# A change to a kernel

A Trainium2 kernel in raw Bass. Each change is traced through the code before it is run; then its result is given, and at the end why.

## The inputs

From the reference program:

~~~python
kernel_name = 'mk_macaron_d1_jaxref_r8_6b26a0'
_drawn_inputs = setup_inputs
def setup_inputs(seed: int=0):
    np.random.seed(seed)
    _w = jnp.asarray
    def _L0_attn_setup():
        import jax, jax.numpy as jnp
        import numpy as np
        HEADS = 8
        BLOCK = 32
        key = jax.random.key(seed)
        ks = jax.random.split(key, 4)
        b, n, d, f = (4, 512, 128, 128)
        x = jax.random.normal(ks[0], (b, n, d), dtype=jnp.float32)
        w_qkv = jax.random.normal(ks[1], (3 * d, d), dtype=jnp.float32) * d ** (-0.5)
        w_out = jax.random.normal(ks[2], (d, d), dtype=jnp.float32) * d ** (-0.5)
        b_out = jnp.zeros((d,), dtype=jnp.float32)
        proj = jax.random.normal(ks[3], (HEADS, d // HEADS, f), dtype=jnp.float32) * (d // HEADS) ** (-0.5)
        return {'x': x, 'w_qkv': w_qkv, 'w_out': w_out, 'b_out': b_out, 'proj': proj}
    _L0_attn_in = _L0_attn_setup()
    def _L0_ffn_setup():
        import jax, jax.numpy as jnp
        import numpy as np
        HIDDEN = 128
        INTER = 512
        key = jax.random.key(seed)
        k1, k2, k3, k4, k5 = jax.random.split(key, 5)
        hidden_states = jax.random.normal(k1, (4, 256, HIDDEN), dtype=jnp.float32)
        W1 = jax.random.normal(k2, (HIDDEN, INTER), dtype=jnp.float32) * (1.0 / np.sqrt(HIDDEN))
        b1 = jax.random.normal(k3, (INTER,), dtype=jnp.float32) * 0.02
        W2 = jax.random.normal(k4, (INTER, HIDDEN), dtype=jnp.float32) * (1.0 / np.sqrt(INTER))
        b2 = jax.random.normal(k5, (HIDDEN,), dtype=jnp.float32) * 0.02
        return {'hidden_states': hidden_states, 'W1': W1, 'b1': b1, 'W2': W2, 'b2': b2}
    _L0_ffn_in = _L0_ffn_setup()
    _d = {'L0_attn_x': _L0_attn_in['x'], 'L0_attn_w_qkv': _L0_attn_in['w_qkv'], 'L0_attn_w_out': _L0_attn_in['w_out'], 'L0_attn_b_out': _L0_attn_in['b_out'], 'L0_attn_proj': _L0_attn_in['proj'], 'L0_ffn_W1': _L0_ffn_in['W1'], 'L0_ffn_b1': _L0_ffn_in['b1'], 'L0_ffn_W2': _L0_ffn_in['W2'], 'L0_ffn_b2': _L0_ffn_in['b2']}
    _x0 = _d['L0_attn_x']
    _d['L0_attn_x'] = jax.random.normal(jax.random.fold_in(jax.random.key(seed), 1), (4, 512, 128), dtype=_x0.dtype)
    del _x0
    return _d
def setup_inputs(seed=0):
    import zlib
    import numpy as np
    out = dict(_drawn_inputs(seed))
    spreads = {'L0_attn_b_out': (0.0, 0.1)}
    factors = {'L0_attn_proj': 4.806, 'L0_ffn_b1': 5.173, 'L0_ffn_b2': 3.11}
    for name, (base, spread) in spreads.items():
        noise = np.random.default_rng([zlib.crc32(name.encode()), seed]).standard_normal(out[name].shape)
        drawn = base * np.exp(spread * noise) if base else spread * noise
        out[name] = jnp.asarray(drawn.astype(out[name].dtype))
    for name, factor in factors.items():
        out[name] = (out[name] * factor).astype(out[name].dtype)
    return out
~~~

## The kernel

This version passes the check below. Parts that the changes do not touch are left out, as marked.

~~~python
from contextlib import ExitStack
import concourse.bass as bass
from concourse import mybir
F32 = mybir.dt.float32
F32R = mybir.dt.float32r
ALU = mybir.AluOpType
ACT = mybir.ActivationFunctionType
P = 128
D = 128
INTER = 512
NI = INTER // P
HEADS = 8
HD = D // HEADS
F = 128
BLOCK = 32
CHUNK = 512
NT = CHUNK // P
NB = P // BLOCK
VW = HD + 1
ROWS = 4 * HD
GROUP = 2
NG = HEADS // GROUP
# ... lines 23 to 25 left out
def macaron_kernel(nc, x, w_qkv, w_out, b_out, proj, W1, b1, W2, b2, out):
    B, N, _ = x.shape
    NC = B * N // CHUNK
    x_chunks = x.rearrange("b n d -> (b n) d").rearrange("(c t p) d -> c p t d", p=P, t=NT)
    out_chunks = out.rearrange("b n d -> (b n) d").rearrange("(c t p) d -> c p t d", p=P, t=NT)
    with ExitStack() as ctx:
        def sb(name, shape, dt=F32):
            return ctx.enter_context(nc.sbuf_tensor(name, shape, dt))
        def sem(name):
            return ctx.enter_context(nc.semaphore(name))
        w1 = sb("w1", [P, INTER])
        w1_hi = sb("w1_hi", [P, INTER], F32R)
        w1_lo = sb("w1_lo", [P, INTER], F32R)
        w2 = sb("w2", [P, NI, D])
# ... lines 40 to 44 left out
        wout_rows = sb("wout_rows", [P, D])
        woutT = sb("woutT", [P, D])
        proj_rows = sb("proj_rows", [ROWS, HEADS, F])
        proj_round = sb("proj_round", [ROWS, HEADS, F], F32R)
        proj_packed = sb("proj_packed", [ROWS + 1, HEADS, F], F32R)
        bias_rows = sb("bias_rows", [NI + 1, D])
        bias_cols = sb("bias_cols", [P, NI + 1])
        bout_bc = sb("bout_bc", [P, D])
# ... lines 53 to 62 stand in the diff
        gap_sq = [sb(f"gap_sq{k}", [P, NT]) for k in range(3)]
        both = [sb(f"both{k}", [P, NT, 2]) for k in range(3)]
        spread = [sb(f"spread{k}", [P, NT]) for k in range(3)]
        mean = [sb(f"mean{k}", [P, NT]) for k in range(3)]
        var_eps = [sb(f"var_eps{k}", [P, NT]) for k in range(3)]
        rstd = [sb(f"rstd{k}", [P, NT]) for k in range(3)]
        xn = [sb(f"xn{k}", [P, NT, D]) for k in range(3)]
        xnT_hi = [sb(f"xnT_hi{k}", [P, CHUNK], F32R) for k in range(3)]
        xnT_lo = [sb(f"xnT_lo{k}", [P, CHUNK], F32R) for k in range(3)]
        hidden = [sb(f"hidden{k}", [P, NI, CHUNK]) for k in range(2)]
# ... lines 73 to 75 left out
        qk_packed = sb("qk_packed", [ROWS + 1, 2, HEADS, CHUNK], F32R)
        expo = sb("expo", [P, 2, 2, CHUNK])
        feat = sb("feat", [P, FEAT_BUFS, 2, CHUNK])
        scores_sb = sb("scores_sb", [P, 2, GROUP, NT, BLOCK])
        v_blocks = sb("v_blocks", [P, NT, HEADS, NB, VW])
        z = sb("z", [P, 2, HEADS // 2, NB])
        z_inv = sb("z_inv", [P, 2, HEADS // 2, NB])
# ... lines 83 to 90 stand in the diff
        stored = sem("stored")
        pool_set = sem("pool_set")
        w_act = sem("w_act")
        consts = sem("consts")
        w_turned = sem("w_turned")
        w_split = sem("w_split")
        turned = [sem(f"turned{k}") for k in range(3)]
        hidden_sum = [sem(f"hidden_sum{k}") for k in range(2)]
        y_sum = [sem(f"y_sum{k}") for k in range(2)]
        y_turned = [sem(f"y_turned{k}") for k in range(2)]
# ... lines 101 to 108 left out
        scores_out = sem("scores_out")
        xn_hi = [sem(f"xn_hi{k}") for k in range(3)]
        hidden_ready = [sem(f"hidden_ready{k}") for k in range(2)]
        y_ready = [sem(f"y_ready{k}") for k in range(2)]
        qk_hi_ready = sem("qk_hi_ready")
        v_ready = sem("v_ready")
        attnT_ready = sem("attnT_ready")
        stat_part = [sem(f"stat_part{k}") for k in range(3)]
        xn_ready = [sem(f"xn_ready{k}") for k in range(3)]
        xn_lo = [sem(f"xn_lo{k}") for k in range(3)]
        feat_ready = sem("feat_ready")
        z_part = sem("z_part")
        attn_ready = sem("attn_ready")
        x1_ready = sem("x1_ready")
        x2_ready = sem("x2_ready")
        x3_ready = sem("x3_ready")
# ... lines 125 to 145 stand in the diff
                    for r in (0, 2 * HD):
                        sp.dma_start(qk_packed[r:r + HD, s, :, :].bitcast(F32),
                                     qk_hi[:, s, :].bitcast(F32)).then_inc(qk_moved, 16)
                wait(sp, qk_lo_ready, c + 1)
                for s in range(2):
                    for r in (HD, 3 * HD):
                        sp.dma_start(qk_packed[r:r + HD, s, :, :].bitcast(F32),
                                     qk_lo[:, s, :].bitcast(F32)).then_inc(qk_moved, 16)
# ... lines 154 to 169 stand in the diff
            sp.wait_ge(stored, 16 * NC)
        @block.tensor
        def _(pe):
            def turn_normed(k, c, bank):
                for t in range(NT):
                    wait(pe, xn_ready[k], NT * c + t + 1)
                    mm = pe.transpose(bank[:, t * P:(t + 1) * P], xn[k][:, t, :], ident[:, :])
                mm.then_inc(turned[k], 1)
            def split_product(bank, w_hi, w_lo, k, tokens=slice(0, CHUNK)):
# ... lines 179 to 193 stand in the diff
                    mm = pe.transpose(bank[:, t * P:(t + 1) * P], yT[k][:, t * P:(t + 1) * P], ident[:, :])
                mm.then_inc(y_turned[k], 1)
            def qk_product(c):
                wait(pe, xn_hi[1], c + 1)
                wait(pe, xn_lo[1], c + 1)
                for s in range(2):
                    mm = split_product(wide[0][:, s, :], wqk_hi[:, s, :], wqk_lo[:, s, :], 1)
                mm.then_inc(qk_sum, 1)
            def v_product(c):
                for t in range(NT):
                    bank, tokens = wide[1][:, 0, t * D:(t + 1) * D], slice(t * P, (t + 1) * P)
                    pe.matmul(bank, xnT_hi[1][:, tokens], wv_hi[:, :], start=True, stop=False)
                    pe.matmul(bank, xnT_hi[1][:, tokens], wv_lo[:, :], start=False, stop=False)
                    mm = pe.matmul(bank, xnT_lo[1][:, tokens], wv_hi[:, :], start=False, stop=True)
                mm.then_inc(v_sum, 1)
            def feature_product(c, h):
                for s in range(2):
                    mm = pe.matmul(wide[h % 2][:, s, :], proj_packed[:, h, :], qk_packed[:, s, h, :],
                                   start=True, stop=True)
                mm.then_inc(t_sum, 1)
# ... lines 214 to 224 stand in the diff
            def mix(c, g):
                wait(pe, scores_out, NG * c + g + 1)
                for hh in range(GROUP):
# ... lines 228 to 234 stand in the diff
                mm.then_inc(mixed, 1)
            def turn_attn(c, bank):
                wait(pe, attn_ready, 2 * c + 2)
                for j in range(NB):
                    mm = pe.transpose(bank[:, j * P:(j + 1) * P],
                                      attn[:, j, :, :].rearrange("p h d -> p (h d)"), ident[:, :])
                mm.then_inc(attn_turned, 1)
            def out_product(c, bank):
                wait(pe, attnT_ready, c + 1)
                for t in range(NT):
                    mm = pe.matmul(bank[:, t * D:(t + 1) * D],
# ... lines 246 to 371 stand in the diff
                wait(act, turned[k], c + 1)
                nc.scalar.copy(xnT_hi[k][:, :], bank).then_inc(xn_hi[k], 1)
            def relu(k, c, i, bank):
                wait(act, hidden_sum[k], NI * c + i + 1)
                nc.scalar.activation(hidden[k][:, i, :], bank, ACT.Relu,
                                     bias=bias_cols[:, i:i + 1]).then_inc(hidden_ready[k], 1)
            def y_out(k, c, bank):
                wait(act, y_sum[k], c + 1)
                nc.scalar.activation(yT[k][:, :], bank, ACT.Identity, bias=bias_cols[:, NI:NI + 1],
                                     scale=0.5).then_inc(y_ready[k], 1)
            def exp(c, h):
                wait(act, t_sum, HEADS * c + h + 1)
                wait(act, feat_ready, HEADS * c + h - 1)
                nc.scalar.activation(expo[:, h % 2, :, :], wide[h % 2][:, :, :], ACT.Exp,
                                     bias=minus_one[:, 0:1]).then_inc(exp_done, 1)
            def scores_copy(c, g):
# ... lines 388 to 394 stand in the diff
                nc.scalar.copy(qk_hi[:, :, :], wide[0][:, :, :]).then_inc(qk_hi_ready, 1)
            def v_copy(c):
                wait(act, v_sum, c + 1)
                wait(act, mixed, NG * c)
                for j in range(NB):
# ... lines 400 to 468 stand in the diff
                base = 4 * c
                for t in range(NT):
                    bn = nc.vector.bn_stats(stats[k][:, t, :], src[:, t, :])
                bn.then_inc(stat_part[k], 1)
                even, odd = stats[k][:, :, 0:3], stats[k][:, :, 3:6]
# ... lines 474 to 479 left out
                nc.vector.tensor_scalar(spread[k][:, :], both[k][:, :, 1], 1.0 / D, EPS, ALU.mult, ALU.add).then_inc(stat_part[k], 1)
# ... lines 481 to 483 left out
            def norm_apply(k, c, src):
                wait(dve, rstd_ready[k], c + 1)
                for t in range(NT):
                    nc.vector.tensor_scalar(xn[k][:, t, :], src[:, t, :], mean[k][:, t:t + 1],
                                            rstd[k][:, t:t + 1], ALU.subtract, ALU.mult).then_inc(xn_ready[k], 1)
            def normed_lo(k, c, bank):
                wait(dve, xn_hi[k], c + 1)
                nc.vector.tensor_tensor(xnT_lo[k][:, :], bank, xnT_hi[k][:, :].bitcast(F32),
                                        ALU.subtract).then_inc(xn_lo[k], 1)
            def feature(c, h):
                wait(dve, exp_done, HEADS * c + h + 1)
                wait(dve, scored, HEADS * c + h + 1 - FEAT_BUFS if h >= FEAT_BUFS else HEADS * c)
                nc.vector.scalar_tensor_tensor(
                    out=feat[:, h % FEAT_BUFS, :, :], in0=expo[:, h % 2, :, :], scalar=1.0,
# ... lines 498 to 504 stand in the diff
                wait(dve, z_part, 4 * c + 2 * half + 1)
                nc.vector.reciprocal(z_inv[:, half, :, :], z[:, half, :, :]).then_inc(z_part, 1)
                wait(dve, z_part, 4 * c + 2 * half + 2)
                wait(dve, attn_turned, c)
                nc.vector.tensor_tensor(
                    attn[:, :, n * half:n * (half + 1), :].rearrange("p j h d -> p h j d"),
# ... lines 511 to 563 stand in the diff
                wait(dve, qk_moved, 8 * 16 * c)
# ... lines 565 to 577 stand in the diff
                nc.vector.tensor_copy(wqk_hi[:, s, :].rearrange("p (d h) -> p d h", h=HEADS),
                                      turned_w[:, s, :].rearrange("p (h d) -> p d h", h=HEADS)).then_inc(w_split, 1)
            nc.vector.tensor_copy(wv_hi[:, :], turned_w[:, 2, :]).then_inc(w_split, 1)
            dve.wait_ge(w_split, 5)
            for s in range(2):
                nc.vector.tensor_tensor(wqk_lo[:, s, :].rearrange("p (d h) -> p d h", h=HEADS),
                                        turned_w[:, s, :].rearrange("p (h d) -> p d h", h=HEADS),
                                        wqk_hi[:, s, :].rearrange("p (d h) -> p d h", h=HEADS).bitcast(F32),
                                        ALU.subtract).then_inc(w_split, 1)
            nc.vector.tensor_tensor(wv_lo[:, :], turned_w[:, 2, :], wv_hi[:, :].bitcast(F32),
                                    ALU.subtract).then_inc(w_split, 1)
            nc.vector.tensor_copy(woutT[:, :], turned_w[:, 3, :]).then_inc(w_split, 1)
            dve.wait_ge(w_loaded[W_PROJ], 16 * 4)
            nc.vector.tensor_copy(proj_round[:, :, :], proj_rows[:, :, :]).then_inc(w_split, 1)
            nc.vector.tensor_copy(proj_packed[0:2 * HD, :, :], proj_rows[0:2 * HD, :, :]).then_inc(w_split, 1)
# ... lines 593 to 613 stand in the diff
                wait(pool, stat_part[k], 4 * (c + 1))
                nc.gpsimd.tensor_tensor(rstd[k][:, :], var_eps[k][:, :], minus_half[:, :], ALU.pow).then_inc(rstd_ready[k], 1)
            def add_bout(c):
                wait(pool, x1_ready, c + 1)
                wait(pool, x2_ready, c)
# ... lines 619 to 631 stand in the diff
            pool.wait_ge(pool_set, 2)
            nc.gpsimd.affine_select(out=ident[:, :], in_=ident[:, :], compare_op=ALU.not_equal, fill=1.0,
# ... lines 634 to 648 stand in the diff
    import numpy as _np
    import concourse.bacc as _bacc
    from concourse import mybir as _mybir
    from concourse.bass_utils import run_bass_kernel_spmd as _run
# ... lines 653 to 663 left out
~~~

## The check

Each version is built for the chip and then run in the instruction-level simulator with its race detector on. The run must end, and the outputs must be finite and agree with the reference within bounds. A version can fail by a data race, a semaphore race, a deadlock, NaN or inf, wrong values, a read of memory that it has not written, or a refusal by the build. The simulator fills memory that was never written with NaN and refuses most reads of bytes that still belong to an earlier tile.

## Change 1, to the kernel above

~~~diff
--- before.py
+++ after.py
@@ -53,10 +53,11 @@
         ident = sb("ident", [P, P])
         minus_half = sb("minus_half", [P, NT])
         minus_one = sb("minus_one", [P, 1])
-        x_in = sb("x_in", [P, NT, D])
+        x_in = sb("x_in", [P, NC, NT, D])
         x1 = sb("x1", [P, NT, D])
         x1_bout = sb("x1_bout", [P, NT, D])
         x2 = sb("x2", [P, NT, D])
+        x2_kept = sb("x2_kept", [P, NT, D])
         x3 = sb("x3", [P, NT, D])
         stats = [sb(f"stats{k}", [P, NT, 6]) for k in range(3)]
         gap = [sb(f"gap{k}", [P, NT]) for k in range(3)]
@@ -83,8 +84,9 @@
         attn = sb("attn", [P, NB, HEADS, HD])
         attnT = sb("attnT", [P, NT, NB, BLOCK])
         wide = [ctx.enter_context(nc.psum_tensor(f"wide{i}", [P, 2, CHUNK], F32)) for i in range(2)]
-        S = [ctx.enter_context(nc.psum_tensor(f"S{i}", [P, CHUNK], F32))[:, :] for i in range(2)]
-        O = ctx.enter_context(nc.psum_tensor("O", [P, 2, CHUNK], F32))
+        S = ctx.enter_context(nc.psum_tensor("S", [P, CHUNK], F32))[:, :]
+        O = ctx.enter_context(nc.psum_tensor("O", [P, CHUNK], F32))[:, :]
+        X = [ctx.enter_context(nc.psum_tensor(f"X{i}", [P, CHUNK], F32))[:, :] for i in range(2)]
         w_loaded = [sem(f"w_loaded{i}") for i in range(7)]
         x_loaded = sem("x_loaded")
         qk_moved = sem("qk_moved")
@@ -125,21 +127,19 @@
         qk_lo_ready = sem("qk_lo_ready")
         rstd_ready = [sem(f"rstd_ready{k}") for k in range(3)]
         x1_bout_ready = sem("x1_bout_ready")
+        x2_kept_ready = sem("x2_kept_ready")
         W_W1, W_QKV, W_BIAS, W_W2, W_PROJ, W_OUT, W_BOUT = range(7)
         def wait(eng, semaphore, count):
             if not isinstance(count, int) or count > 0:
                 eng.wait_ge(semaphore, count)
         block = ctx.enter_context(nc.Block())
         def schedule(eng, step):
-            step(0, True, None)
+            step(0, ffn_a=False, prepare=True, ffn_b=False)
             with eng.Fori(1, NC - 1) as c:
-                step(c, True, True)
-            step(NC - 1, None, True)
+                step(c, ffn_a=True, prepare=True, ffn_b=True)
+            step(NC - 1, ffn_a=False, prepare=False, ffn_b=True)
         @block.sync
         def _(sp):
-            def load_x(c):
-                wait(sp, x1_ready, c)
-                sp.dma_start(x_in[:, :, :], x_chunks[c]).then_inc(x_loaded, 16)
             def move_qk(c):
                 wait(sp, qk_hi_ready, c + 1)
                 for s in range(2):
@@ -154,16 +154,17 @@
             def store(c):
                 wait(sp, x3_ready, c + 1)
                 sp.dma_start(out_chunks[c], x3[:, :, :]).then_inc(stored, 16)
-            def step(c, ffn_a, ffn_b):
-                if ffn_a is not None:
-                    load_x(c + 1)
+            def step(c, ffn_a, prepare, ffn_b):
+                if prepare:
                     move_qk(c + 1)
-                if ffn_b is not None:
+                if ffn_b:
                     store(c - 1)
-            load_x(0)
+            sp.dma_start(x_in[:, 0, :, :], x_chunks[0]).then_inc(x_loaded, 16)
             sp.dma_start(w1[:, :], W1).then_inc(w_loaded[W_W1], 16)
             sp.dma_start(wqkv_rows[:, :, :], w_qkv.rearrange("(s r) d -> r s d", s=3)).then_inc(w_loaded[W_QKV], 16)
             sp.dma_start(w2[:, :, :], W2.rearrange("(i p) d -> p i d", p=P)).then_inc(w_loaded[W_W2], 16)
+            for c in range(1, NC):
+                sp.dma_start(x_in[:, c, :, :], x_chunks[c]).then_inc(x_loaded, 16)
             move_qk(0)
             schedule(sp, step)
             store(NC - 1)
@@ -179,15 +180,14 @@
                 pe.matmul(bank, w_hi, xnT_hi[k][:, tokens], start=True, stop=False)
                 pe.matmul(bank, w_lo, xnT_hi[k][:, tokens], start=False, stop=False)
                 return pe.matmul(bank, w_hi, xnT_lo[k][:, tokens], start=False, stop=True)
-            def ffn_up(k, half, pair):
-                for i in range(2):
-                    cols = slice((2 * half + i) * P, (2 * half + i + 1) * P)
-                    split_product(pair[:, i, :], w1_hi[:, cols], w1_lo[:, cols], 2 * k).then_inc(hidden_sum[k], 1)
-            def ffn_down(k, c, bank):
-                for i in range(NI):
-                    wait(pe, hidden_ready[k], NI * c + i + 1)
-                    mm = pe.matmul(bank, w2[:, i, :], hidden[k][:, i, :], start=(i == 0), stop=(i == NI - 1))
-                mm.then_inc(y_sum[k], 1)
+            def ffn_up(k, i, bank):
+                cols = slice(i * P, (i + 1) * P)
+                split_product(bank, w1_hi[:, cols], w1_lo[:, cols], 2 * k).then_inc(hidden_sum[k], 1)
+            def ffn_down(k, c, i, bank):
+                wait(pe, hidden_ready[k], NI * c + i + 1)
+                mm = pe.matmul(bank, w2[:, i, :], hidden[k][:, i, :], start=(i == 0), stop=(i == NI - 1))
+                if i == NI - 1:
+                    mm.then_inc(y_sum[k], 1)
             def turn_y(k, c, bank):
                 wait(pe, y_ready[k], c + 1)
                 for t in range(NT):
@@ -214,11 +214,13 @@
             def score(c, h):
                 g = h // GROUP
                 wait(pe, feat_ready, HEADS * c + h + 1)
+                if h and h % GROUP == 0:
+                    wait(pe, scores_out, NG * c + h // GROUP)
                 for t in range(NT):
                     for j in range(NB):
                         tok = slice(t * P + j * BLOCK, t * P + (j + 1) * BLOCK)
                         col = ((h % GROUP) * NT + t) * BLOCK
-                        mm = pe.matmul(S[g % 2][j * BLOCK:(j + 1) * BLOCK, col:col + BLOCK],
+                        mm = pe.matmul(S[j * BLOCK:(j + 1) * BLOCK, col:col + BLOCK],
                                        feat[:, h % FEAT_BUFS, 1, tok], feat[:, h % FEAT_BUFS, 0, tok],
                                        start=True, stop=True)
                 mm.then_inc(scored, 1)
@@ -228,7 +230,7 @@
                     h = g * GROUP + hh
                     col = (h % (HEADS // 2)) * NB * VW
                     for t in range(NT):
-                        mm = pe.matmul(O[t * BLOCK:(t + 1) * BLOCK, h // (HEADS // 2), col:col + NB * VW],
+                        mm = pe.matmul(O[t * BLOCK:(t + 1) * BLOCK, col:col + NB * VW],
                                        scores_sb[:, g % 2, hh, t, :],
                                        v_blocks[:, t, h, :, :].rearrange("p j w -> p (j w)"),
                                        start=True, stop=True)
@@ -246,126 +248,130 @@
                                    attnT[:, t, :, :].rearrange("p j q -> p (j q)"), woutT[:, :],
                                    start=True, stop=True)
                 mm.then_inc(out_sum, 1)
-            def step(c, ffn_a, ffn_b):
-                O0, O1 = O[:, 0, :], O[:, 1, :]
+            def ffn_a_early(c):
+                wait(pe, xn_lo[0], c + 1)
+                for i in range(NI):
+                    if i >= 2:
+                        wait(pe, hidden_ready[0], NI * c + i - 1)
+                    ffn_up(0, i, X[i % 2])
+                wait(pe, hidden_ready[0], NI * c + 3)
+                for i in range(NI):
+                    ffn_down(0, c, i, X[0])
+                turn_y(0, c, X[1])
+            def step(c, ffn_a, prepare, ffn_b):
                 wait(pe, qk_moved, 8 * 16 * (c + 1))
-                wait(pe, qk_lo_ready, c + 1)
                 feature_product(c, 0)
+                if ffn_b:
+                    turn_normed(2, c - 1, X[0])
                 wait(pe, v_ready, NB * (c + 1))
                 feature_product(c, 1)
-                wait(pe, x2_ready, c)
+                if ffn_a:
+                    turn_normed(0, c + 1, X[1])
                 score(c, 0)
                 wait(pe, feat_ready, HEADS * c + 1)
                 feature_product(c, 2)
+                if ffn_a:
+                    wait(pe, xn_lo[2], c)
+                    wait(pe, xn_lo[0], c + 2)
+                    ffn_up(0, 0, X[0])
+                    ffn_up(0, 1, X[1])
                 score(c, 1)
-                if ffn_b is not None:
-                    turn_normed(2, c - 1, O1)
                 wait(pe, feat_ready, HEADS * c + 2)
                 feature_product(c, 3)
-                wait(pe, attnT_ready, c)
+                if ffn_a:
+                    wait(pe, hidden_ready[0], NI * (c + 1) + 1)
+                    ffn_up(0, 2, X[0])
+                    wait(pe, hidden_ready[0], NI * (c + 1) + 2)
+                    ffn_up(0, 3, X[1])
                 score(c, 2)
-                if ffn_a is not None:
-                    wait(pe, xn_lo[2], c)
-                    turn_normed(0, c + 1, O1)
+                wait(pe, x2_ready, c)
+                mix(c, 0)
                 wait(pe, feat_ready, HEADS * c + 3)
                 feature_product(c, 4)
+                if ffn_a:
+                    wait(pe, hidden_ready[0], NI * (c + 1) + 3)
+                    ffn_down(0, c + 1, 0, X[0])
+                    ffn_down(0, c + 1, 1, X[0])
                 score(c, 3)
-                if ffn_a is not None:
-                    wait(pe, xn_lo[0], c + 2)
-                    wait(pe, feat_ready, HEADS * c + 4)
-                    ffn_up(0, 0, wide[1])
-                mix(c, 0)
-                if ffn_a is not None:
-                    wait(pe, feat_ready, HEADS * c + 5)
-                    ffn_up(0, 1, wide[0])
-                    wait(pe, hidden_ready[0], NI * (c + 1) + 2)
-                else:
-                    wait(pe, feat_ready, HEADS * c + 4)
+                wait(pe, feat_ready, HEADS * c + 4)
                 feature_product(c, 5)
-                wait(pe, scores_out, NG * c + 1)
+                if ffn_a:
+                    ffn_down(0, c + 1, 2, X[0])
+                    ffn_down(0, c + 1, 3, X[0])
                 score(c, 4)
-                if ffn_a is not None:
-                    wait(pe, hidden_ready[0], NI * (c + 1) + 4)
-                else:
-                    wait(pe, feat_ready, HEADS * c + 5)
+                mix(c, 1)
+                wait(pe, feat_ready, HEADS * c + 5)
                 feature_product(c, 6)
+                if ffn_a:
+                    turn_y(0, c + 1, X[1])
                 score(c, 5)
-                if ffn_a is not None:
-                    ffn_down(0, c + 1, O1)
-                mix(c, 1)
+                if ffn_b:
+                    wait(pe, xn_lo[2], c)
+                    ffn_up(1, 0, X[0])
                 wait(pe, feat_ready, HEADS * c + 6)
                 feature_product(c, 7)
-                wait(pe, scores_out, NG * c + 2)
                 score(c, 6)
-                if ffn_a is not None:
-                    turn_y(0, c + 1, O1)
+                wait(pe, attn_ready, 2 * c + 1)
+                mix(c, 2)
+                if ffn_b:
+                    if ffn_a:
+                        wait(pe, x1_ready, c + 2)
+                    ffn_up(1, 1, X[1])
                 score(c, 7)
-                if ffn_a is not None:
-                    wait(pe, x1_ready, c + 2)
-                else:
-                    wait(pe, xn_lo[2], c)
-                mix(c, 2)
-                if ffn_b is not None:
-                    wait(pe, xn_lo[2], c)
+                if ffn_b:
+                    wait(pe, hidden_ready[1], NI * (c - 1) + 1)
+                    ffn_up(1, 2, X[0])
+                    wait(pe, hidden_ready[1], NI * (c - 1) + 2)
+                    ffn_up(1, 3, X[1])
+                mix(c, 3)
+                if prepare:
+                    if ffn_b:
+                        wait(pe, hidden_ready[1], NI * (c - 1) + 3)
+                    turn_normed(1, c + 1, X[0])
                     wait(pe, feat_ready, HEADS * c + 7)
-                    ffn_up(1, 0, wide[0])
+                    qk_product(c + 1)
+                if ffn_b:
+                    wait(pe, hidden_ready[1], NI * c)
+                turn_attn(c, X[1])
+                if prepare:
                     wait(pe, feat_ready, HEADS * c + 8)
-                    ffn_up(1, 1, wide[1])
-                mix(c, 3)
-                if ffn_a is not None:
-                    wait(pe, scores_out, NG * c + 3)
-                    turn_normed(1, c + 1, S[0])
-                    if ffn_b is not None:
-                        wait(pe, hidden_ready[1], NI * (c - 1) + 2)
-                    else:
-                        wait(pe, feat_ready, HEADS * c + 7)
-                    qk_product(c + 1)
-                wait(pe, scores_out, NG * c + 4)
-                turn_attn(c, S[1])
-                if ffn_b is not None:
-                    ffn_down(1, c - 1, O1)
-                out_product(c, O0)
-                if ffn_a is not None:
-                    if ffn_b is not None:
-                        wait(pe, hidden_ready[1], NI * c)
-                    else:
-                        wait(pe, feat_ready, HEADS * c + 8)
                     v_product(c + 1)
-                if ffn_b is not None:
-                    wait(pe, xn_lo[1], c + 2 if ffn_a is not None else c + 1)
-                    wait(pe, scores_out, NG * c + 3)
-                    turn_y(1, c - 1, S[0])
+                out_product(c, O)
+                if ffn_b:
+                    for i in range(NI):
+                        ffn_down(1, c - 1, i, X[0])
+                    turn_y(1, c - 1, X[1])
             pe.wait_ge(consts, 1)
-            turn_normed(0, 0, O[:, 1, :])
             pe.wait_ge(w_loaded[W_BIAS], 32)
-            pe.transpose(S[0][:, 0:NI + 1], bias_rows[:, :], ident[0:NI + 1, 0:NI + 1]).then_inc(w_turned, 1)
+            pe.transpose(S[:, 0:NI + 1], bias_rows[:, :], ident[0:NI + 1, 0:NI + 1]).then_inc(w_turned, 1)
+            turn_normed(0, 0, X[1])
             pe.wait_ge(w_loaded[W_QKV], 16)
             for s in range(3):
                 pe.transpose(wide[1][:, 0, s * D:(s + 1) * D], wqkv_rows[:, s, :], ident[:, :])
             pe.wait_ge(w_loaded[W_OUT], 16)
             pe.transpose(wide[1][:, 0, 3 * D:4 * D], wout_rows[:, :], ident[:, :]).then_inc(w_turned, 1)
             pe.wait_ge(w_split, 2)
-            pe.wait_ge(xn_lo[0], 1)
-            ffn_up(0, 0, wide[0])
+            pe.wait_ge(w_loaded[W_W2], 16)
+            ffn_a_early(0)
+            turn_normed(1, 0, X[0])
             pe.wait_ge(w_split, 9)
-            ffn_up(0, 1, wide[1])
-            pe.wait_ge(w_loaded[W_W2], 16)
-            ffn_down(0, 0, O[:, 1, :])
-            turn_y(0, 0, O[:, 0, :])
-            turn_normed(1, 0, S[0])
             qk_product(0)
             v_product(0)
-            pe.wait_ge(w_split, 14)
-            pe.wait_ge(consts, 6)
+            pe.wait_ge(x1_ready, 1)
+            turn_normed(0, 1, X[1])
+            ffn_a_early(1)
+            pe.wait_ge(w_split, 13)
+            pe.wait_ge(consts, 7)
             schedule(pe, step)
-            pe.wait_ge(y_ready[1], NC - 1)
-            turn_normed(2, NC - 1, O[:, 1, :])
+            turn_normed(2, NC - 1, X[0])
             pe.wait_ge(xn_lo[2], NC)
-            ffn_up(1, 0, wide[0])
-            ffn_up(1, 1, wide[1])
-            pe.wait_ge(x2_ready, NC)
-            ffn_down(1, NC - 1, O[:, 0, :])
-            turn_y(1, NC - 1, O[:, 1, :])
+            ffn_up(1, 0, wide[0][:, 0, :])
+            ffn_up(1, 1, wide[0][:, 1, :])
+            ffn_up(1, 2, wide[1][:, 0, :])
+            ffn_up(1, 3, wide[1][:, 1, :])
+            for i in range(NI):
+                ffn_down(1, NC - 1, i, X[0])
+            turn_y(1, NC - 1, O)
         @block.scalar
         def _(act):
             def normed_hi(k, c, bank):
@@ -388,7 +394,7 @@
                 wait(act, scored, HEADS * c + GROUP * (g + 1))
                 wait(act, mixed, NG * c + g - 1)
                 nc.scalar.copy(scores_sb[:, g % 2, :, :, :].rearrange("p h t q -> p (h t q)"),
-                               S[g % 2][:, 0:GROUP * NT * BLOCK]).then_inc(scores_out, 1)
+                               S[:, 0:GROUP * NT * BLOCK]).then_inc(scores_out, 1)
             def qk_copy(c):
                 wait(act, qk_sum, c + 1)
                 wait(act, qk_moved, 8 * 16 * c)
@@ -400,69 +406,78 @@
                     rows = slice(j * BLOCK, (j + 1) * BLOCK)
                     nc.scalar.copy(v_blocks[rows, :, :, j, 0:HD].rearrange("p t h d -> p (t h) d"),
                                    wide[1][rows, 0, :].rearrange("p (th d) -> p th d", d=HD)).then_inc(v_ready, 1)
-            def step(c, ffn_a, ffn_b):
-                exp(c, 0)
-                exp(c, 1)
-                exp(c, 2)
-                scores_copy(c, 0)
-                if ffn_b is not None:
-                    normed_hi(2, c - 1, O[:, 1, :])
-                exp(c, 3)
-                if ffn_a is not None:
-                    normed_hi(0, c + 1, O[:, 1, :])
-                exp(c, 4)
-                scores_copy(c, 1)
-                if ffn_a is not None:
-                    relu(0, c + 1, 0, wide[1][:, 0, :])
-                    relu(0, c + 1, 1, wide[1][:, 1, :])
-                    relu(0, c + 1, 2, wide[0][:, 0, :])
-                    relu(0, c + 1, 3, wide[0][:, 1, :])
-                exp(c, 5)
-                exp(c, 6)
-                scores_copy(c, 2)
-                if ffn_a is not None:
-                    y_out(0, c + 1, O[:, 1, :])
-                exp(c, 7)
-                scores_copy(c, 3)
-                if ffn_b is not None:
-                    relu(1, c - 1, 0, wide[0][:, 0, :])
-                    relu(1, c - 1, 1, wide[0][:, 1, :])
-                    relu(1, c - 1, 2, wide[1][:, 0, :])
-                    relu(1, c - 1, 3, wide[1][:, 1, :])
-                if ffn_a is not None:
-                    normed_hi(1, c + 1, S[0][:, :])
-                    qk_copy(c + 1)
+            def attn_copy(c):
                 wait(act, attn_turned, c + 1)
                 wait(act, out_sum, c)
                 nc.scalar.copy(attnT[:, :, :, :].rearrange("p t j q -> p j t q"),
-                               S[1][:, :].rearrange("p (j t q) -> p j t q", j=NB, t=NT)).then_inc(attnT_ready, 1)
-                if ffn_b is not None:
-                    y_out(1, c - 1, O[:, 1, :])
-                if ffn_a is not None:
+                               X[1].rearrange("p (j t q) -> p j t q", j=NB, t=NT)).then_inc(attnT_ready, 1)
+            def step(c, ffn_a, prepare, ffn_b):
+                exp(c, 0)
+                if ffn_b:
+                    normed_hi(2, c - 1, X[0])
+                exp(c, 1)
+                if ffn_a:
+                    normed_hi(0, c + 1, X[1])
+                exp(c, 2)
+                if ffn_a:
+                    relu(0, c + 1, 0, X[0])
+                    relu(0, c + 1, 1, X[1])
+                scores_copy(c, 0)
+                exp(c, 3)
+                if ffn_a:
+                    relu(0, c + 1, 2, X[0])
+                    relu(0, c + 1, 3, X[1])
+                exp(c, 4)
+                scores_copy(c, 1)
+                exp(c, 5)
+                if ffn_a:
+                    y_out(0, c + 1, X[0])
+                exp(c, 6)
+                scores_copy(c, 2)
+                if ffn_b:
+                    relu(1, c - 1, 0, X[0])
+                exp(c, 7)
+                if ffn_b:
+                    relu(1, c - 1, 1, X[1])
+                scores_copy(c, 3)
+                if ffn_b:
+                    relu(1, c - 1, 2, X[0])
+                    relu(1, c - 1, 3, X[1])
+                if prepare:
+                    normed_hi(1, c + 1, X[0])
+                    qk_copy(c + 1)
+                attn_copy(c)
+                if prepare:
                     v_copy(c + 1)
+                if ffn_b:
+                    y_out(1, c - 1, X[0])
             act.dma_start(bias_rows[0:NI, :], b1.rearrange("(i p) -> i p", p=P)).then_inc(w_loaded[W_BIAS], 16)
             act.dma_start(bias_rows[NI:NI + 1, :], b2.rearrange("(a d) -> a d", a=1)).then_inc(w_loaded[W_BIAS], 16)
             act.dma_start(wout_rows[:, :], w_out).then_inc(w_loaded[W_OUT], 16)
             for r in range(0, ROWS, HD):
                 act.dma_start(proj_rows[r:r + HD, :, :], proj.rearrange("h d f -> d h f")).then_inc(w_loaded[W_PROJ], 16)
             act.dma_start(bout_bc[:, :], b_out.rearrange("(a d) -> a d", a=1).broadcast_to([P, D])).then_inc(w_loaded[W_BOUT], 16)
-            normed_hi(0, 0, O[:, 1, :])
             act.wait_ge(w_turned, 1)
-            nc.scalar.copy(bias_cols[:, 0:NI], S[0][:, 0:NI])
-            nc.scalar.mul(bias_cols[:, NI:NI + 1], S[0][:, NI:NI + 1], 0.5).then_inc(w_act, 1)
+            nc.scalar.copy(bias_cols[:, 0:NI], S[:, 0:NI])
+            nc.scalar.mul(bias_cols[:, NI:NI + 1], S[:, NI:NI + 1], 0.5).then_inc(w_act, 1)
+            normed_hi(0, 0, X[1])
             act.wait_ge(w_act, 1)
             for i in range(NI):
-                relu(0, 0, i, wide[i // 2][:, i % 2, :])
-            y_out(0, 0, O[:, 1, :])
-            normed_hi(1, 0, S[0][:, :])
+                relu(0, 0, i, X[i % 2])
+            y_out(0, 0, X[0])
+            normed_hi(1, 0, X[0])
             qk_copy(0)
-            act.wait_ge(consts, 6)
+            act.wait_ge(consts, 7)
             v_copy(0)
+            normed_hi(0, 1, X[1])
+            for i in range(NI):
+                relu(0, 1, i, X[i % 2])
+            y_out(0, 1, X[0])
             schedule(act, step)
-            normed_hi(2, NC - 1, O[:, 1, :])
+            normed_hi(2, NC - 1, X[0])
             for i in range(NI):
                 relu(1, NC - 1, i, wide[i // 2][:, i % 2, :])
-            y_out(1, NC - 1, O[:, 0, :])
+            y_out(1, NC - 1, X[0])
         @block.vector
         def _(dve):
             def norm_stats(k, c, src):
@@ -498,7 +513,7 @@
                     in1=wide[h % 2][:, :, :], op0=ALU.min, op1=ALU.max).then_inc(feat_ready, 1)
             def divide(c, half):
                 n = HEADS // 2
-                sums = O[:, half, 0:n * NB * VW].rearrange("p (h j w) -> p h j w", h=n, j=NB)
+                sums = O[:, 0:n * NB * VW].rearrange("p (h j w) -> p h j w", h=n, j=NB)
                 wait(dve, mixed, NG * c + 2 * (half + 1))
                 nc.vector.tensor_scalar(z[:, half, :, :], sums[:, :, :, HD], Z_EPS, None,
                                         ALU.add).then_inc(z_part, 1)
@@ -511,53 +526,52 @@
                     sums[:, :, :, 0:HD],
                     z_inv[:, half, :, :].rearrange("p h (j a) -> p h j a", a=1).broadcast_to([P, n, NB, HD]),
                     ALU.mult).then_inc(attn_ready, 1)
-            def step(c, ffn_a, ffn_b):
-                O0, O1 = O[:, 0, :], O[:, 1, :]
+            def step(c, ffn_a, prepare, ffn_b):
+                if ffn_b:
+                    norm_apply(2, c - 1, x2)
+                if ffn_a:
+                    norm_stats(0, c + 1, x_in[:, c + 1, :, :])
                 feature(c, 0)
-                if ffn_b is not None:
-                    norm_apply(2, c - 1, x2)
+                if ffn_b:
+                    normed_lo(2, c - 1, X[0])
+                if ffn_a:
+                    norm_apply(0, c + 1, x_in[:, c + 1, :, :])
                 feature(c, 1)
-                if ffn_a is not None:
-                    wait(dve, x_loaded, 16 * (c + 2))
-                    norm_stats(0, c + 1, x_in)
-                feature(c, 2)
-                if ffn_a is not None:
-                    norm_apply(0, c + 1, x_in)
-                if ffn_b is not None:
-                    normed_lo(2, c - 1, O1)
-                feature(c, 3)
-                if ffn_a is not None:
-                    normed_lo(0, c + 1, O1)
-                feature(c, 4)
-                feature(c, 5)
+                if ffn_a:
+                    normed_lo(0, c + 1, X[1])
+                for h in range(2, 6):
+                    feature(c, h)
+                divide(c, 0)
                 feature(c, 6)
-                divide(c, 0)
+                if ffn_a:
+                    ffn_a_residual(c + 1)
+                    norm_stats(1, c + 1, x1)
                 feature(c, 7)
-                if ffn_a is not None:
-                    wait(dve, y_turned[0], c + 2)
-                    wait(dve, x1_bout_ready, c + 1)
-                    add_residual(x1, x_in, O1, x1_ready)
-                    wait(dve, x1_ready, c + 2)
-                    norm_stats(1, c + 1, x1)
+                if prepare:
                     norm_apply(1, c + 1, x1)
                 divide(c, 1)
-                if ffn_a is not None:
-                    normed_lo(1, c + 1, S[0][:, :])
+                if prepare:
+                    normed_lo(1, c + 1, X[0])
                     qk_lo_part(c + 1)
                 wait(dve, out_sum, c + 1)
                 wait(dve, x1_bout_ready, c + 1)
-                if ffn_b is not None:
-                    wait(dve, y_turned[1], c)
-                    if ffn_a is None:
-                        wait(dve, stored, 16 * (c - 1))
-                    add_residual(x3, x2, S[0], x3_ready)
-                wait(dve, x3_ready, c)
-                add_residual(x2, x1_bout, O0, x2_ready)
+                if ffn_b:
+                    wait(dve, x2_kept_ready, c)
+                add_residual(x2, x1_bout, O, x2_ready)
                 wait(dve, x2_ready, c + 1)
                 norm_stats(2, c, x2)
+                if ffn_b:
+                    wait(dve, y_turned[1], c)
+                    if not prepare:
+                        wait(dve, stored, 16 * (c - 1))
+                    add_residual(x3, x2_kept, X[1], x3_ready)
+            def ffn_a_residual(c):
+                wait(dve, y_turned[0], c + 1)
+                wait(dve, x1_bout_ready, c)
+                add_residual(x1, x_in[:, c, :, :], X[1], x1_ready)
+                wait(dve, x1_ready, c + 1)
             def add_residual(dst, src, bank, ready):
-                nc.vector.tensor_tensor(dst[:, :, :].rearrange("p t d -> p (t d)"),
-                                        src[:, :, :].rearrange("p t d -> p (t d)"), bank,
+                nc.vector.tensor_tensor(dst[:, :, :], src[:, :, :], bank.rearrange("p (t d) -> p t d", d=D),
                                         ALU.add).then_inc(ready, 1)
             def qk_lo_part(c):
                 wait(dve, qk_hi_ready, c + 1)
@@ -565,13 +579,13 @@
                 nc.vector.tensor_tensor(qk_lo[:, :, :], wide[0][:, :, :], qk_hi[:, :, :].bitcast(F32),
                                         ALU.subtract).then_inc(qk_lo_ready, 1)
             dve.wait_ge(x_loaded, 16)
-            norm_stats(0, 0, x_in)
+            norm_stats(0, 0, x_in[:, 0, :, :])
             dve.wait_ge(w_loaded[W_W1], 16)
             nc.vector.tensor_copy(w1_hi[:, :], w1[:, :]).then_inc(w_split, 1)
             dve.wait_ge(w_split, 1)
             nc.vector.tensor_tensor(w1_lo[:, :], w1[:, :], w1_hi[:, :].bitcast(F32), ALU.subtract).then_inc(w_split, 1)
-            norm_apply(0, 0, x_in)
-            normed_lo(0, 0, O[:, 1, :])
+            norm_apply(0, 0, x_in[:, 0, :, :])
+            normed_lo(0, 0, X[1])
             dve.wait_ge(w_turned, 2)
             turned_w = wide[1][:, 0, :].rearrange("p (s c) -> p s c", c=D)
             for s in range(2):
@@ -593,21 +607,24 @@
             dve.wait_ge(w_split, 10)
             nc.vector.tensor_tensor(proj_packed[2 * HD:ROWS, :, :], proj_rows[2 * HD:ROWS, :, :],
                                     proj_round[2 * HD:ROWS, :, :].bitcast(F32), ALU.subtract).then_inc(w_split, 1)
-            nc.vector.memset(proj_packed[ROWS:ROWS + 1, :, :].bitcast(F32), 1.0).then_inc(w_split, 1)
-            nc.vector.memset(qk_packed[ROWS:ROWS + 1, :, :, :].bitcast(F32), 1.0).then_inc(w_split, 1)
-            dve.wait_ge(y_turned[0], 1)
-            add_residual(x1, x_in, O[:, 0, :], x1_ready)
-            dve.wait_ge(x1_ready, 1)
+            dve.wait_ge(x_loaded, 16 * NC)
+            norm_stats(0, 1, x_in[:, 1, :, :])
+            ffn_a_residual(0)
             norm_stats(1, 0, x1)
+            norm_apply(0, 1, x_in[:, 1, :, :])
             norm_apply(1, 0, x1)
-            normed_lo(1, 0, S[0][:, :])
+            normed_lo(1, 0, X[0])
             qk_lo_part(0)
+            normed_lo(0, 1, X[1])
+            ffn_a_residual(1)
+            norm_stats(1, 1, x1)
             schedule(dve, step)
             norm_apply(2, NC - 1, x2)
-            normed_lo(2, NC - 1, O[:, 1, :])
+            normed_lo(2, NC - 1, X[0])
             dve.wait_ge(y_turned[1], NC)
+            dve.wait_ge(x2_kept_ready, NC)
             dve.wait_ge(stored, 16 * (NC - 1))
-            add_residual(x3, x2, O[:, 1, :], x3_ready)
+            add_residual(x3, x2_kept, O, x3_ready)
         @block.gpsimd
         def _(pool):
             def reciprocal_root(k, c):
@@ -619,13 +636,20 @@
                 nc.gpsimd.tensor_tensor(x1_bout[:, :, :], x1[:, :, :],
                                         bout_bc[:, :].rearrange("p (a d) -> p a d", a=1).broadcast_to([P, NT, D]),
                                         ALU.add).then_inc(x1_bout_ready, 1)
-            def step(c, ffn_a, ffn_b):
-                if ffn_a is not None:
+            def keep_x2(c):
+                wait(pool, x2_ready, c + 1)
+                nc.gpsimd.tensor_copy(x2_kept[:, :, :], x2[:, :, :]).then_inc(x2_kept_ready, 1)
+            def step(c, ffn_a, prepare, ffn_b):
+                if ffn_a:
                     reciprocal_root(0, c + 1)
+                if ffn_b:
+                    keep_x2(c - 1)
+                if ffn_a:
                     reciprocal_root(1, c + 1)
+                reciprocal_root(2, c)
+                if prepare:
                     add_bout(c + 1)
-                reciprocal_root(2, c)
-                if ffn_b is not None:
+                if ffn_b:
                     wait(pool, stored, 16 * c)
             nc.gpsimd.memset(minus_half[:, :], -0.5).then_inc(pool_set, 1)
             nc.gpsimd.memset(ident[:, :], 0.0).then_inc(pool_set, 1)
@@ -634,15 +658,21 @@
                                     base=0, pattern=[[-1, P]], channel_multiplier=1).then_inc(consts, 1)
             reciprocal_root(0, 0)
             nc.gpsimd.memset(minus_one[:, :], -1.0)
+            nc.gpsimd.memset(proj_packed[ROWS:ROWS + 1, :, :].bitcast(F32), 1.0)
+            nc.gpsimd.memset(qk_packed[ROWS:ROWS + 1, :, :, :].bitcast(F32), 1.0).then_inc(consts, 1)
+            pool.wait_ge(consts, 2)
             nc.gpsimd.memset(v_blocks[:, :, :, :, :], 0.0).then_inc(consts, 1)
-            pool.wait_ge(consts, 2)
+            pool.wait_ge(consts, 3)
             for j in range(NB):
                 nc.gpsimd.memset(v_blocks[j * BLOCK:(j + 1) * BLOCK, :, :, j, HD:VW], 1.0).then_inc(consts, 1)
-                pool.wait_ge(consts, 3 + j)
+                pool.wait_ge(consts, 4 + j)
             pool.wait_ge(w_loaded[W_BOUT], 16)
+            reciprocal_root(0, 1)
             reciprocal_root(1, 0)
             add_bout(0)
+            reciprocal_root(1, 1)
             schedule(pool, step)
+            keep_x2(NC - 1)
 _INS = ['L0_attn_x', 'L0_attn_w_qkv', 'L0_attn_w_out', 'L0_attn_b_out', 'L0_attn_proj',
         'L0_ffn_W1', 'L0_ffn_b1', 'L0_ffn_W2', 'L0_ffn_b2']
 def kernel(**inputs):
~~~

### Trace

1. Hunks in order.
- SBUF: `x_in` gains an NC axis; `x2_kept` is new.
- PSUM: `S` shrinks to one bank, `O` to one, and `X[0]`, `X[1]` are new.
- Semaphores: `x2_kept_ready` is new. `schedule` passes three flags.
- SP: `load_x` goes; all chunks are loaded up front on `x_loaded`.
- PE: `ffn_up` and `ffn_down` work per tile on `X`; `score` and `mix` use single banks; there is a new step order, a new prologue, and waits `w_split` 13 and `consts` 7.
- ACT: new order over `X`, `attn_copy`, `consts` 7.
- DVE: new order, `ffn_a_residual`, and the two ones-row memsets leave.
- Pool: `keep_x2`, and the two memsets arrive on `consts`.

2. Space. With CHUNK = 512, NC = 4*512/512 = 4. `x_in` grows from 2 KiB to 8 KiB per partition and `x2_kept` adds 2 KiB; growth is small. PSUM: `wide` takes 2*2 = 4 banks, `S` 1, `O` 1 and `X` 2, so 8 of 8. Each fits its bank. Space closes.

3. Pool constants. Does `consts` 7 exist? affine_select gives 1. The `qk_packed` memset gives 2, with the `proj_packed` memset before it on the same engine. The `v_blocks` zero gives 3, and the four ones-memsets give 4 to 7; `pool.wait_ge(consts, 4 + j)` ends at 7. ACT and PE both wait 7, which is reached. The row written is ROWS = 64, a start on a quadrant boundary, in SBUF, so the operand is within GpSimd's reach. PE's consts wait covers both ones rows before the first `feature_product`.

4. `w_split`, the other half of that move. Increments, all on DVE:
- `w1_hi` 1, `w1_lo` 2.
- `wqk_hi` twice, 3 and 4; `wv_hi` 5, matched by `dve.wait_ge(w_split, 5)`.
- `wqk_lo` twice, 6 and 7; `wv_lo` 8; `woutT` 9, matched by `pe.wait_ge(w_split, 9)`.
- `proj_round` 10, matched by `dve.wait_ge(w_split, 10)`; `proj_packed[0:2 * HD]` 11.
- The subtract into `proj_packed[2 * HD:ROWS]` 12.

Before the change, the two memsets gave 13 and 14, and PE waited 14: the old total equals the old wait. The diff removes both `.then_inc(w_split, 1)` lines from DVE. The relocated memsets increment `consts` (one of them) or nothing (the other).

5. The question is whether PE's new line `pe.wait_ge(w_split, 13)` can be met. The total is 12. The instructions that follow the subtract on DVE are `norm_stats(0, 1, ...)`, `ffn_a_residual(0)` and so on; they increment `stat_part`, `x1_ready`, `xn_ready` and similar names. The printed ACT and Pool programs name `w_act`, `pool_set` and `consts`, never `w_split`. The left-out ranges near the statistics lie inside `norm_stats`, whose printed increments are on `stat_part`; the others are declarations and the run wrapper. The old 14 agrees with the printed count, leaving no room for a hidden increment. The semaphore stops at 12, so PE stands at this wait.

6. Does PE get there? Its prologue: bias transpose to `S`, `turn_normed(0, 0, X[1])`, weight transposes, then `ffn_a_early(0)`. In it, `ffn_up` 2 waits `hidden_ready[0]` 1, `ffn_up` 3 waits 2, and 3 guards `X[0]` before `ffn_down`; ACT's `y_out(0, 0, X[0])` leads to `turn_y` on `X[1]`, whose fourth relu was met by `ffn_down` i = 3. `turn_normed(1, 0, X[0])` follows `y_ready`, so `X[0]` has been read. Then `qk_product(0)`, `v_product(0)`, `x1_ready` 1, `turn_normed(0, 1, X[1])`, and `ffn_a_early(1)`, which waits `xn_lo[0]` 2. DVE issues `normed_lo(0, 1, X[1])` after `qk_lo_part(0)`, with both inputs available, so nothing earlier holds PE. It reaches the 13 wait with 12 counted.

7. What follows from the stall. `schedule(pe, step)` never starts, so `feature_product(0, 0)` never increments `t_sum`; ACT stops in `exp(0, 0)`, DVE in `feature(0, 0)` on `exp_done`, and SP at `x3_ready` for the stores or earlier in `move_qk`. Nothing outside PE waits to supply `w_split`. All engines are held.

8. `x_loaded` on SP. Chunk 0 posts 16, and chunks 1 to 3 post 16 each with no wait between, while DVE's first wait is `dve.wait_ge(x_loaded, 16)`. Could parts of chunk 1 fill that count? The Trainium skill's DMA page says a DMA's engines finish independently and that two DMAs in flight sharing one semaphore can satisfy an early wait before the first has landed. So the wait for 16 is unsound by that page; `16 * NC` is sound since it is the total. Three weight loads stand between in issue order, which is not completion order. This is a possible semaphore race; whether the detector treats one queue's increments as ordered is not settled by the printed lines.

9. Remaining buffers, briefly. `x1` is overwritten by `ffn_a_residual(1)` after `x1_bout_ready` 1, so `add_bout(0)` has read it. `x2` is overwritten in step c after `x2_kept_ready` c, which covers the Pool copy; PE never reads it. For c = 1, `score(c, 2)` waits `scores_out` 5, the evacuation of the single `S`. `mix(c, 2)` waits `attn_ready` 2c+1, so half 0 in `O` has been divided. `out_product` writes `O` after `turn_attn` waited `attn_ready` 2c+2. These close.

10. Weighing. The `w_split` shortfall is certain on every schedule: 12 increments against a wait for 13. The `x_loaded` sharing is real by the hardware rule but depends on how DMA completions are modelled, and if it is reported it would come earlier. The forecast is a hang at PE's entry to the schedule, with the semaphore race as the alternative.

Verdict before the run: it deadlocks (chance of passing: 3 in 100).

### Result

The version failed with a semaphore race.

~~~text
SemaphoreRace: DVE (I-1435) waits for semaphore $107 x_loaded >= 16, which can be met by SP (I-52) (incremented it to 16) and also by SP (I-56) (incremented it to 32): on hardware the wait may pass after either.
~~~

## Trying a fix

Step 8 found this: DVE I-1435 is the chunk 0 wait for 16, SP I-52 that load, I-56 a later load on `x_loaded`. Chunks 1 to 3 need their own semaphore. Step 5's shortfall is separate: `w_split` ends at 12, so 13 must become 12.

~~~diff
--- before.py
+++ after.py
@@ -90,4 +90,5 @@
         w_loaded = [sem(f"w_loaded{i}") for i in range(7)]
         x_loaded = sem("x_loaded")
+        x_rest_loaded = sem("x_rest_loaded")
         qk_moved = sem("qk_moved")
         stored = sem("stored")
@@ -165,5 +166,5 @@
             sp.dma_start(w2[:, :, :], W2.rearrange("(i p) d -> p i d", p=P)).then_inc(w_loaded[W_W2], 16)
             for c in range(1, NC):
-                sp.dma_start(x_in[:, c, :, :], x_chunks[c]).then_inc(x_loaded, 16)
+                sp.dma_start(x_in[:, c, :, :], x_chunks[c]).then_inc(x_rest_loaded, 16)
             move_qk(0)
             schedule(sp, step)
@@ -361,5 +362,5 @@
             turn_normed(0, 1, X[1])
             ffn_a_early(1)
-            pe.wait_ge(w_split, 13)
+            pe.wait_ge(w_split, 12)
             pe.wait_ge(consts, 7)
             schedule(pe, step)
@@ -608,5 +609,5 @@
             nc.vector.tensor_tensor(proj_packed[2 * HD:ROWS, :, :], proj_rows[2 * HD:ROWS, :, :],
                                     proj_round[2 * HD:ROWS, :, :].bitcast(F32), ALU.subtract).then_inc(w_split, 1)
-            dve.wait_ge(x_loaded, 16 * NC)
+            dve.wait_ge(x_rest_loaded, 16 * (NC - 1))
             norm_stats(0, 1, x_in[:, 1, :, :])
             ffn_a_residual(0)
~~~

Only chunk 0 can now meet the wait for 16, and the wait for 48 on `x_rest_loaded` needs all three other loads, so neither passes early. PE's wait for 12 is met by the subtract into `proj_packed`. One more semaphore is the only new resource. The main risk is a hazard in the reordered steps over `X`, `O` or `x2_kept` that the first stop hid. Chance of passing: 85 in 100.

The patched version failed with a data race.

~~~text
RaceCondition: Serialization hazard (Pool instruction with Q7 core 4 writing SBUF partitions 64-79 then Pool instruction with Q7 core 0 writing SBUF partitions 64-79): the earlier instruction is Pool instruction #10 and engine Pool is only synchronized with Pool instructions through #6 when the current instruction issues; two Q7 cores both reading, or both writing, the same 16 SBUF partitions at the same time can corrupt data and hang the Pool engine (seen on trn2 hardware). Make the Pool engine wait for the earlier instruction's completion before it issues the current one.
Earlier instruction:
I-1868 :  PL Memset out=[dt.float32@minus_one_set:[[1, 128], [1, 1]]] mode=Const constant=3212836864 
Current instruction:
I-1869 :  PL Memset out=[dt.float32@proj_packed_set+65536:[[1024, 1], [1, 1024]]] mode=Const constant=1065353216 
~~~

### A second try, on top of the first

The semaphore race is gone, and a Pool hazard it hid now shows. The earlier instruction, #10, sets `minus_one` on 128 partitions, so core 4 writes 64-79. The change moved the `proj_packed` row memset, at ROWS = 64, to Pool right behind it; cores count from the operand's start partition, so core 0 writes there. Pool is synchronized only through #6. The `qk_packed` row has the same start, so one wait before both rows must cover `minus_one`. `pool_set` stands at 2 after its two memsets; a third increment and a wait for 3 supply that. The two rows share core 0. `v_blocks` waits for `consts` 2 and its ones blocks wait for 3 to 6, with 7 awaited before the full-width operations.

~~~diff
--- before.py
+++ after.py
@@ -659,5 +659,6 @@
                                     base=0, pattern=[[-1, P]], channel_multiplier=1).then_inc(consts, 1)
             reciprocal_root(0, 0)
-            nc.gpsimd.memset(minus_one[:, :], -1.0)
+            nc.gpsimd.memset(minus_one[:, :], -1.0).then_inc(pool_set, 1)
+            pool.wait_ge(pool_set, 3)
             nc.gpsimd.memset(proj_packed[ROWS:ROWS + 1, :, :].bitcast(F32), 1.0)
             nc.gpsimd.memset(qk_packed[ROWS:ROWS + 1, :, :, :].bitcast(F32), 1.0).then_inc(consts, 1)
~~~

Pool now issues the two row memsets only after `minus_one` has completed, so core 4 is done with partitions 64-79 before core 0 starts. The printed increments bring `pool_set` to exactly 3, and the last comes from the instruction ahead of the wait, so no deadlock follows. No memory or semaphore is added. What remains is a hazard later in the reordered steps over `X`, `O` or `x2_kept`; the order of those reads and writes appears closed. Chance of passing: 84 in 100.

The patched version passed the check.

The run confirms the three repairs together (it was not made on a chip). Each mended fault is cured: chunk 0 has its own count, and Pool waits before the row memsets. No run tested `pe.wait_ge(w_split, 12)` alone; it rests on the count of printed increments. The loads keep their overlap; the row memsets lose theirs with `minus_one`. Writing both rows on DVE again would also end the Pool hazard.

## Why change 1 failed

Among DMAs that each add 16 to one semaphore, an increment that a wait did not count is safe only when it is ordered after the wait or after the increments that the wait counted. The Trainium skill's DMA page gives the ground: each DMA's engines post their +1 independently, so a later DMA's early completions can fill an earlier one's count, and a chip could read chunk 0 before it has all landed. Before change 1, `load_x` began with `wait(sp, x1_ready, c)`, so a next load was issued only after DVE had consumed the previous chunk.

The second fault has its own rule: a Pool compute instruction counts its cores from the start partition of the operand, so two instructions with different starts can put two cores on the same 16 partitions; where both read or both write there, a wait or an explicit drain must stand between them. Before change 1 both ones rows were set on DVE, where no Q7 core is involved.

The trace in hindsight. The forecast was wrong in the ranking of step 10. Step 8 found the reported fault, quoted `dve.wait_ge(x_loaded, 16)` and called it unsound, then left it as only possible, supposing that one queue's increments might count as ordered. The DMA page says completion is not FIFO per issuing engine, and the wait is the first DVE instruction printed after the helper functions, well before PE's `w_split` wait.

The shortfall of steps 4 to 6 holds on recount: twelve printed increments against `pe.wait_ge(w_split, 13)`. The patched version waits for 12 and passed; no run got as far as showing the hang at 13.

Step 3 is right about the count of `consts` and about the start of the rows, but no step asked whether the relocated memsets needed a wait on the Pool engine. They did, as the first try's run showed; the patched version adds `pool.wait_ge(pool_set, 3)` after `minus_one`.

To carry over. When a change removes the wait that kept one DMA at a time on a semaphore, check every partial-count wait on it: below the total of the DMAs in flight it can pass on a later DMA's increments, and that outranks a hang met later. When it moves work to Pool, compare its start partitions and ranges with those of every Pool instruction that may still be running beside it, not only the neighbouring one.
